# A change to a kernel

A Trainium2 kernel in raw Bass. Each change is traced through the code before it is run; then its result is given, and at the end why.

## The inputs

The reference program's inputs, by name, type and shape:

~~~text
L0_attn_x: float32 [16, 512, 128]
L0_attn_w_q: float32 [128, 128]
L0_attn_w_k: float32 [128, 32]
L0_attn_w_v: float32 [128, 32]
L0_attn_w_o: float32 [128, 128]
L0_ffn_Wr: float32 [8, 128]
L0_ffn_br: float32 [8]
L0_ffn_W1: float32 [8, 512, 128]
L0_ffn_b1: float32 [8, 512]
L0_ffn_W2: float32 [8, 128, 512]
L0_ffn_b2: float32 [8, 128]
L0_ffn_gamma: float32 [128]
L0_ffn_beta: float32 [128]
~~~

## The kernel

This version passes the check below. Parts that the changes do not touch are left out, as marked.

~~~python
import numpy as np
import concourse.bass as bass
from concourse import mybir
from contextlib import ExitStack
BATCH, SEQ, D = 16, 512, 128
HEADS, KV, HD = 16, 4, 8
REP = HEADS // KV
E, F = 8, 512
P = 128
T = SEQ // P
FC = F // P
QK = (HEADS + KV) * HD
QKV = QK + KV * HD
CAP, EPS, THETA = 50.0, 1e-5, 10000.0
TERMS = 8
# ... lines 16 to 30 stand in the diff
LEAD = X_RING // 2
W_RING, B_RING = 4, 8
X_LOADS = 4
PICK_RING = 3
# ... lines 35 to 77 stand in the diff
        return ("scores", b, g, k)
    return ((("normalise_x", b + 1), s(0), s(1), "slot", ("y_transpose", b - 1, 2), s(2), "slot", ("exp", b, 0, 0),
             ("x_transpose", b + 1), s(3), ("pv", b - 1, 3, 0), "slot", s(4), ("pv", b - 1, 3, 1), "slot", ("exp", b, 0, 1),
# ... lines 81 to 87 left out
            (s(0), s(1), "slot", ("k_transpose", b + 1, 0), s(2), ("k_transpose", b + 1, 1), "slot", ("exp", b, 3, 0),
             ("q_transpose", b + 1, 0), s(3), ("y_transpose", b, 1), ("q_transpose", b + 1, 1), "slot", ("pv", b, 2, 0),
# ... lines 90 to 96 stand in the diff
        span = LAST_SLOT_STEP - FIRST_SLOT_STEP
        want = (NSLOT + LAG) * min(max(n + 1 - FIRST_SLOT_STEP, 0), span) // span
        count = want - slots_done
# ... lines 100 to 103 left out
        slots_done = want
        step = [part for part in step if part != "slot"]
        if not count:
            for u, k in ((0, 1), (1, 4)):
                step.remove(("exp", b, g, u))
                step.insert(step.index(("scores", b, g, k)) + 1, ("exp", b, g, u))
# ... lines 110 to 119 stand in the diff
        if n in COMBINE_AT:
            c = COMBINE_AT[n]
# ... lines 122 to 126 left out
        step += [("finish", c) for c in FINISH.get(n, ())]
        for part in step:
# ... lines 129 to 135 stand in the diff
ATTENTION = ("normalise_x", "scores", "y_transpose", "exp", "x_transpose", "pv", "qkv", "qk_rms", "y_tok", "split", "out_proj",
# ... lines 137 to 141 left out
def diag_slots():
    place = {}
    for pair in range(2):
        first, second = (0, 1) if pair == 0 else (3, 4)
# ... lines 146 to 152 left out
PLACE = diag_slots()
def build_program(nc, x, w_q, w_k, w_v, w_o, b1t, w1t, w2t, wrt, br, b2, gamma, beta, rope, out):
    f32 = mybir.dt.float32
    bf16 = mybir.dt.bfloat16
    i32 = mybir.dt.int32
    ALU = mybir.AluOpType
    ACT = mybir.ActivationFunctionType
    X = mybir.AxisListType.X
    ctx = ExitStack()
    with ctx:
        def sb(name, shape, dt=f32):
# ... lines 164 to 173 stand in the diff
        w_qkv = sb("w_qkv", [P, QKV])
        w_out = sb("w_out", [P, D])
# ... lines 176 to 183 left out
        ident_b = sb("ident_b", [P, P], bf16)
# ... lines 185 to 194 stand in the diff
        xnT = sb("xnT", [P, T * P])
        stats = [sb(f"stats{i}", [P, T, 6]) for i in range(2)]
# ... lines 197 to 212 left out
        yT = sb("yT", [P, T * P])
# ... lines 214 to 224 stand in the diff
            at = [0]
            def cut(n, dt=f32):
                v = of[:, at[0]:at[0] + n]
                at[0] += n
                assert at[0] <= of.shape[1], at[0]
# ... lines 230 to 249 stand in the diff
        cut = cuts()
        picked = [cut(T * PICKS * D).rearrange("p (t j d) -> p t j d", t=T, j=PICKS) for _ in range(PICK_RING)]
        c_mv = cut(TILES * 2).rearrange("p (t k) -> p t k", k=2)
        c_ve, c_rstd, c_tmp = (cut(TILES) for _ in range(3))
        zero_rows = probs[1][:, 0:ZERO_ROWS * DW]
        ps_score = [ctx.enter_context(nc.psum_tensor(f"ps_score{i}", [P, SLOT], f32)) for i in range(2)]
        ps_y = ctx.enter_context(nc.psum_tensor("ps_y", [P, SEQ], f32))
        ps_hid = ctx.enter_context(nc.psum_tensor("ps_hid", [P, F], f32))
# ... lines 258 to 270 stand in the diff
        ms_ready, rms_chain = sem("ms_ready"), sem("rms_chain")
        qkn_ready, rope_ready, rope_step = sem("qkn_ready"), sem("rope_ready"), sem("rope_step")
        rows_ready, split_ready = sem("rows_ready"), sem("split_ready")
        kq_ready, beta_added = sem("kq_ready"), sem("beta_added")
        score_full, score_free = sem("score_full"), sem("score_free")
        exp_done, mask_done = sem("exp_done"), sem("mask_done")
        pv_done, y_free = sem("pv_done"), sem("y_free")
        den_ready = sem("den_ready")
        xs_loaded = [sem(f"xs_loaded{i}") for i in range(X_RING)]
        w1_loaded = [sem(f"w1_loaded{i}") for i in range(W_RING)]
        w2_loaded = [sem(f"w2_loaded{i}") for i in range(W_RING)]
        hid_full, hid_free = sem("hid_full"), sem("hid_free")
        o_ready = sem("o_ready")
        o_stored = [sem(f"o_stored{i}") for i in range(O_RING)]
        picked_in = [sem(f"picked_in{i}") for i in range(PICK_RING)]
        ids_made = sem("ids_made")
# ... lines 287 to 293 stand in the diff
                pe.wait_ge(misc_free[n % MISC_RING], n // MISC_RING)
            return ps_misc[n % MISC_RING]
# ... lines 296 to 299 left out
        def freed(part):
            n = USE[part]
            return misc_free[n % MISC_RING], n // MISC_RING + 1
        roots = [part for part in ORDER if part[0] == "root"]
# ... lines 304 to 309 stand in the diff
        @block.sync
        def _(sp):
            def weights(pairs):
                for dst, src in pairs:
                    sp.dma_start(dst, src).then_inc(w_loaded, 16)
            for b in range(BATCH):
# ... lines 316 to 322 left out
                elif b == X_LOADS - 1:
                    weights(((wr_sb[:, :], wrt), (br_sb[:, :], br.rearrange("(o e) -> o e", o=1).broadcast_to([P, E])),
                             (cos2[:, :, :], rope[0].rearrange("(t p) d -> p t d", p=P)),
                             (sin2[:, :, :], rope[1].rearrange("(t p) d -> p t d", p=P)), (w_out[:, :], w_o),
                             (gb[:, 0, :], gamma.rearrange("(o e) -> o e", o=1).broadcast_to([P, D])),
# ... lines 328 to 344 stand in the diff
                sp.dma_start(w1_t[n % W_RING][:, :], w1t[:, bass.ds(e * F, F)]).then_inc(w1_loaded[n % W_RING], 16)
                sp.dma_start(b1_t[n % B_RING][:, :], b1t[:, bass.ds(e * FC, FC)]).then_inc(w1_loaded[n % W_RING], 16)
            def load_w2(n):
                e = sp.value_load(tile_e[0:1, n:n + 1], min_val=0, max_val=E - 1)
                sp.dma_start(w2_t[n % W_RING][:, :].rearrange("p (k d) -> p k d", d=D),
                             w2t[:, bass.ds(e * FC, FC), :]).then_inc(w2_loaded[n % W_RING], 16)
                sp.dma_start(b2_t[n % W_RING][:, :], b2[bass.ds(e, 1), :].broadcast_to([P, D])).then_inc(w2_loaded[n % W_RING], 16)
            def slot(s):
# ... lines 353 to 361 left out
                if m >= 0:
                    sp.wait_ge(o_ready, m + 1)
# ... lines 364 to 383 stand in the diff
                elif part == "picks":
# ... lines 385 to 391 stand in the diff
            nc.gpsimd.memset(before[:, :], 1.0).then_inc(consts_made, 1)
            nc.gpsimd.memset(ones_b[:, :], 1.0).then_inc(consts_made, 1)
            for i in range(2):
# ... lines 395 to 408 stand in the diff
            nc.gpsimd.affine_select(out=ident[:, :], in_=ident[:, :], compare_op=ALU.not_equal, fill=1.0, base=0,
                                    pattern=[[-1, P]], channel_multiplier=1).then_inc(consts_made, 1)
            nc.gpsimd.affine_select(out=before[:, :], in_=before[:, :], compare_op=ALU.is_gt, fill=0.0, base=0,
# ... lines 412 to 417 stand in the diff
                    v = probs[g % 2][:, s * SLOT:(s + 1) * SLOT]
# ... lines 419 to 424 left out
                    nc.gpsimd.affine_select(out=part, in_=part, compare_op=ALU.is_ge, fill=0.0, base=0,
# ... lines 426 to 445 stand in the diff
                elif part == "scatter":
                    scatter(*a)
# ... lines 448 to 450 left out
        def _(act):
# ... lines 452 to 459 stand in the diff
                nc.scalar.activation(probs[g % 2][:, k * SLOT:(k + 1) * SLOT], ps_score[(SLOTS * g + k) % 2][:, :],
# ... lines 461 to 466 left out
            def x_norm(c):
# ... lines 468 to 471 left out
                last.then_inc(act_xn, 1)
            def take_router(part):
                bank, free = drain(act, part)
# ... lines 475 to 481 stand in the diff
                    return
# ... lines 483 to 487 left out
            for item in ORDER:
                part, *a = item
                if part == "scores":
                    tanh(*a)
# ... lines 492 to 501 stand in the diff
                elif part == "slot":
                    hidden(*a)
        @block.tensor
        def _(pe):
            pe.wait_ge(consts_made, 12)
            def scores(b, g, k):
# ... lines 508 to 513 left out
                for (h, i), at in sorted(PLACE.items(), key=lambda it: (it[1] % 512, it[1])):
# ... lines 515 to 519 left out
                    rows = slice(ROWS * (head % 2), ROWS * (head % 2) + ROWS)
# ... lines 521 to 538 left out
            def four_transposes(bank, part):
                for t in range(T):
                    last = nc.tensor.transpose(bank[:, t * P:(t + 1) * P], part(t), ident[:, :])
                last.then_inc(misc_full, 1)
# ... lines 543 to 570 left out
            def k_transpose(item):
                _, b, which = item
                pe.wait_ge(rows_ready, b * 9 + 9)
                bank = fill(pe, item)[:, :].bitcast(bf16)
                for v in range(2):
                    for t in range(T):
                        at, pair = (v * T + t) * P, 2 * which + v
# ... lines 578 to 581 left out
            def q_transpose(item):
# ... lines 583 to 587 left out
                                               ident_b[:, :])
# ... lines 589 to 599 stand in the diff
                bank = fill(pe, item)
                for t in range(T):
                    last = nc.tensor.matmul(bank[:, t * E:(t + 1) * E], rxT[c % 2][:, t * P:(t + 1) * P], wr_sb[:, :],
# ... lines 603 to 628 stand in the diff
                s = item[1]
                bank = fill(pe, item)
                if s < NSLOT:
                    pe.wait_ge(xs_loaded[s % X_RING], 16 * (s // X_RING + 1))
# ... lines 633 to 685 left out
        def _(dve):
# ... lines 687 to 703 left out
            def row_stats(b):
# ... lines 705 to 708 left out
                for t in range(T):
                    V.bn_aggr(mv[:, b * T + t, :], stats[b % 2][:, t, :]).then_inc(aggr_done, 1)
            def row_root(item):
                _, b0, b1 = item
                base = roots.index(item) * (NEWTON + 1)
                v = slice(b0 * T, b1 * T)
                dve.wait_ge(aggr_done, b1 * T)
# ... lines 716 to 730 stand in the diff
                for t in range(T):
                    V.tensor_scalar(xn[:, t, :], x_res[:, (b * T + t) * D:(b * T + t + 1) * D],
                                    mv[:, b * T + t:b * T + t + 1, 0], rstd[:, b * T + t:b * T + t + 1],
                                    ALU.subtract, ALU.mult).then_inc(xn_ready, 1)
            def take(item, dst):
                bank, free = drain(dve, item)
                V.tensor_copy(dst, bank[:, :]).then_inc(free, 1)
            def take_qkv(item):
                _, b, half = item
# ... lines 740 to 742 left out
                bank, free = drain(dve, item)
# ... lines 744 to 826 left out
            def add_out(item):
                b = item[1]
                bank, free = drain(dve, item)
                v = x_res[:, b * T * D:(b + 1) * T * D]
                V.tensor_tensor(v, v, bank[:, :], ALU.add).then_inc(free, 1)
                dve.wait_ge(*freed(item))
                v = v.rearrange("p (t d) -> p t d", t=T)
                V.tensor_tensor(v, v, gb[:, 1, :].unsqueeze(1).broadcast_to([P, T, D]), ALU.add).then_inc(beta_added, 1)
            steps = [0]
            def link(ins):
# ... lines 837 to 871 stand in the diff
            def starts(item):
                bank, free = drain(dve, item)
                V.tensor_scalar(cnt_i, bank[:, 0:E], float(P - 1), None, ALU.add).then_inc(free, 1)
                dve.wait_ge(*freed(item))
# ... lines 876 to 882 left out
                assert a is incl
                link(V.tensor_tensor(start, incl, nt, ALU.subtract))
# ... lines 885 to 907 stand in the diff
                bank, free = drain(dve, item)
                if s < NSLOT:
                    last = V.tensor_copy(xsT[s % T_RING][:, :], bank[:, 0:P])
# ... lines 911 to 918 stand in the diff
                    dve.wait_ge(*freed(item))
                    V.tensor_tensor(o_row[m % O_RING][:, :], o_row[m % O_RING][:, :], xs[m % X_RING][:, 0:D], ALU.add).then_inc(o_ready, 1)
            def sum_picks(c):
                both = picked[c % PICK_RING]
# ... lines 923 to 938 stand in the diff
                    last = V.bn_aggr(c_mv[:, t, :], stats[0][:, t % T, :])
                last.then_inc(c_mv_ready, 1)
            def group_root(i):
                v = slice(GROUPS[i][0] * T, (GROUPS[i][-1] + 1) * T)
                base = i * (NEWTON + 1)
                dve.wait_ge(c_mv_ready, GROUPS[i][-1] + 1)
                V.tensor_scalar(c_ve[:, v], c_mv[:, v, 1], EPS, None, ALU.add).then_inc(c_chain, 1)
                dve.wait_ge(c_chain, base + 1)
                newton(c_chain, base + 1, c_ve[:, v], c_rstd[:, v], c_tmp[:, v])
            def finish(c):
                group = [c in group for group in GROUPS].index(True)
# ... lines 950 to 961 stand in the diff
                part, *a = item
                if part == "stats":
                    row_stats(*a)
# ... lines 965 to 971 stand in the diff
                elif part == "x_transpose":
# ... lines 973 to 989 left out
                    take(item, yT[:, :])
# ... lines 991 to 997 stand in the diff
                elif part == "top":
                    top(*a)
# ... lines 1000 to 1038 left out
~~~

## The check

Each version is built for the chip and then run in the instruction-level simulator with its race detector on. The run must end, and the outputs must be finite and agree with the reference within bounds. A version can fail by a data race, a semaphore race, a deadlock, NaN or inf, wrong values, a read of memory that it has not written, or a refusal by the build. The simulator fills memory that was never written with NaN and refuses most reads of bytes that still belong to an earlier tile.

## Change 1, to the kernel above

~~~diff
--- before.py
+++ after.py
@@ -16,15 +16,18 @@
 ROWS = TERMS * HD
 SLOT = 1024
 MASKS = 5
-DW = D + 2
+DW = D + 1
 SLOTS = 5
 TILES = BATCH * T
 PICKS = 2
-HALVES = 2
-HB = BATCH // HALVES
-HT = HB * T
-NT = HT * PICKS + E - 1
-NSLOT = HALVES * NT
+PARTS = [range(0, 4), range(4, 12), range(12, 16)]
+PART = [[c in part for part in PARTS].index(True) for c in range(BATCH)]
+HT = [len(part) * T for part in PARTS]
+NT = [n * PICKS + E - 1 for n in HT]
+FIRST_TILE = [sum(NT[:h]) for h in range(len(PARTS) + 1)]
+NSLOT = FIRST_TILE[-1]
+XT = max(HT)
+XB = XT // T
 LAG, H_LAG = 4, 2
 STEPS = BATCH * KV
 X_RING, O_RING = 9, 4
@@ -35,43 +38,45 @@
 W_LOADS = 10
 MISC_RING = 2
 T_RING = 3
-ZERO_ROWS, ZERO_DMAS = 9, 8
-assert ZERO_ROWS * ZERO_DMAS >= NT
+ZERO_ROWS = 9
+ZERO_DMAS = [-(-n // ZERO_ROWS) for n in NT]
 NEWTON = 11
-FIRST_SLOT_STEP, LAST_SLOT_STEP = 12, 55
-FIRST_SCATTER, SCATTERS_A_STEP = (3, 19), (8, 6)
-COMBINE_AT = {36 + 2 * c: c for c in range(HB)} | {56 + c: HB + c for c in range(HB)}
+FIRST_SLOT_STEP, LAST_SLOT_STEP = 7, 59
+SCATTER_STEPS = [(2, 6), (11, 20), (26, 40)]
+COMBINE_AT = {25 + 2 * c: c for c in range(4)} | {47 + 3 * k // 2: 4 + k for k in range(8)} | {60 + k: 12 + k for k in range(4)}
 GROUPS = [range(0, 4), range(4, 8), range(8, 12), range(12, 14), range(14, 16)]
-FINISH = {43: [0], 44: [1], 45: [2], 46: [3], 51: [4], 52: [5], 53: [6], 54: [7], 60: [8], 61: [9], 62: [10, 11], 63: [12, 13]}
+FINISH = {33: [0], 34: [1], 35: [2], 36: [3], 53: [4], 54: [5], 55: [6], 56: [7], 59: [8], 60: [9], 61: [10], 62: [11], 63: [12, 13]}
 def opening():
     rms = [("qk_rms", 0, k) for k in range(5)] + [("split", 0, k) for k in range(4)]
     out = [("stats", 0), ("stats", 1), ("root", 0, 2), ("normalise_x", 0), ("x_norm", 0), ("x_norm", 1), ("stats", 2),
-           ("x_transpose", 0), ("stats", 3), ("qkv", 0, 0), ("stats", 4), ("qkv", 0, 1), ("stats", 5), ("stats", 6), ("stats", 7),
-           ("root", 2, HB)]
+           ("x_transpose", 0), ("stats", 3), ("qkv", 0, 0), ("qkv", 0, 1),
+           ("root", 2, 4)]
     for k, part in enumerate(rms):
-        if k < HB:
+        if k < 4:
             out += [("router_transpose", k)]
-        if 1 <= k <= HB:
+        if 1 <= k <= 4:
             out += [("router", k - 1)]
         out += [part]
-        if k + 2 < HB:
+        if k + 2 < 4:
             out += [("x_norm", k + 2)]
     return out + [("k_transpose", 0, 0), ("k_transpose", 0, 1)] + [("q_transpose", 0, t) for t in range(T)]
 def router_extras():
     at = {n: [] for n in range(STEPS + KV)}
-    at[0] += [("top", 0)]
-    at[1] += [("count", 0), ("total", 0)]
-    at[2] += [("rank", 0)]
-    for c in range(HB, BATCH):
-        at[4 + (c - HB) // 2] += [("stats", c)]
-    at[8] += [("root", HB, BATCH)]
-    for c in range(HB, BATCH):
-        n = 12 + (c - HB) // 2
-        at[n - (c % 2 == 0)] += [("x_norm", c)]
-        at[n] += [("router_transpose", c)]
-        at[n + c % 2] += [("router", c)]
-    at[17] += [("top", 1)]
-    at[18] += [("count", 1), ("total", 1), ("rank", 1)]
+    def part(h, stats, norm, top):
+        for k, c in enumerate(PARTS[h]):
+            if h:
+                at[stats + k // 2] += [("stats", c)]
+                n = norm + k // 2
+                at[n - (k % 2 == 0)] += [("x_norm", c)]
+                at[n] += [("router_transpose", c)]
+                at[n + k % 2] += [("router", c)]
+        if h:
+            at[stats + (len(PARTS[h]) - 1) // 2] += [("root", PARTS[h][0], PARTS[h][-1] + 1)]
+        at[top] += [("top", h)]
+        at[top + 1] += [("count", h), ("total", h), ("rank", h)]
+    part(0, 0, 0, 0)
+    part(1, 1, 6, 10)
+    part(2, 17, 20, 23)
     return at
 def attention_step(b, g):
     def s(k):
@@ -90,7 +95,7 @@
              ("q_transpose", b + 1, 2), s(4), "slot", ("q_transpose", b + 1, 3), ("exp", b, 3, 1), ("pv", b, 2, 1)))[g]
 def make_order():
     out, extras = opening(), router_extras()
-    slots_done, scattered = 0, [0, 0]
+    slots_done = 0
     for n in range(STEPS + KV):
         b, g = n // KV, n % KV
         step = list(attention_step(b, g))
@@ -110,10 +115,10 @@
         more = extras[n]
         for k in reversed(range(len(more))):
             step.insert((2 * k + 1) * len(step) // (2 * len(more)), more[k])
-        for h in range(HALVES):
-            if n >= FIRST_SCATTER[h]:
-                more = [("scatter", h, k) for k in range(scattered[h], min(scattered[h] + SCATTERS_A_STEP[h], HT * PICKS))]
-                scattered[h] += len(more)
+        for h, (first, last) in enumerate(SCATTER_STEPS):
+            if first <= n < last:
+                todo = range(HT[h] * PICKS * (n - first) // (last - first), HT[h] * PICKS * (n + 1 - first) // (last - first))
+                more = [("scatter", h, k) for k in todo]
                 for u in (1, 0):
                     i = step.index(("exp", b, g, u)) + 1
                     step[i:i] = more[u * len(more) // 2:(u + 1) * len(more) // 2]
@@ -129,7 +134,7 @@
             if part[0] in ATTENTION and not 0 <= part[1] < BATCH:
                 continue
             out.append(part)
-    assert slots_done == NSLOT + LAG and scattered == [HT * PICKS] * 2
+    assert slots_done == NSLOT + LAG
     out += [("finish", c) for c in GROUPS[-1]]
     assert len(set(out)) == len(out)
     return out
@@ -164,10 +169,10 @@
             return ctx.enter_context(nc.sbuf_tensor(name, shape, dt))
         def sem(name):
             return ctx.enter_context(nc.semaphore(name))
-        rows_in = [nc.dram_tensor(f"rows_in{h}", [ZERO_DMAS * ZERO_ROWS * P, DW], f32).ap() for h in range(HALVES)]
-        rows_out = [nc.dram_tensor(f"rows_out{h}", [PICKS * (HT * P + ZERO_ROWS * P), D], f32).ap() for h in range(HALVES)]
+        rows_in = [nc.dram_tensor(f"rows_in{h}", [ZERO_DMAS[h] * ZERO_ROWS * P, DW], f32).ap() for h in range(len(PARTS))]
+        rows_out = [nc.dram_tensor(f"rows_out{h}", [PICKS * XT * P + ZERO_ROWS * P, D], f32).ap() for h in range(len(PARTS))]
         x_res = sb("x_res", [P, BATCH * T * D])
-        xn_half = sb("xn_half", [P, HT, DW])
+        xn_half = sb("xn_half", [P, XT, DW])
         u = xn_half[:, :, 0:D]
         w1_t = [sb(f"w1_t{i}", [P, F]) for i in range(W_RING)]
         w2_t = [sb(f"w2_t{i}", [P, F]) for i in range(W_RING)]
@@ -185,10 +190,10 @@
         before = sb("before", [P, P], bf16)
         ones_b = sb("ones_b", [P, 1], bf16)
         rev_e = sb("rev_e", [P, E])
-        slot_nr = sb("slot_nr", [P, NT])
+        slot_nr = sb("slot_nr", [P, max(NT)])
         mv = sb("mv", [P, TILES, 2])
         rstd = sb("rstd", [P, TILES])
-        shift = sb("shift", [P, HT])
+        shift = sb("shift", [P, HT[0]])
         ve = sb("ve", [P, TILES])
         nr_tmp = sb("nr_tmp", [P, TILES])
         xn = sb("xn", [P, T, D])
@@ -214,11 +219,10 @@
         weight = sb("weight", [P, TILES])
         slot_i = sb("slot_i", [P, PICKS, TILES], i32)
         tile_e = sb("tile_e", [P, NSLOT], i32)
-        tile_rev = sb("tile_rev", [P, NSLOT])
+        token = sb("token", [P, XT], i32)
         xsT = [sb(f"xsT{i}", [P, P]) for i in range(T_RING)]
         hT = [sb(f"hT{i}", [P, F]) for i in range(T_RING)]
         o_row = [sb(f"o_row{i}", [P, D]) for i in range(O_RING)]
-        o_idx = [sb(f"o_idx{i}", [P, 1], i32) for i in range(O_RING)]
         xs = [sb(f"xs{i}", [P, DW]) for i in range(X_RING)]
         space = sb("space", [P, 3456])
         def cuts(of=space):
@@ -230,20 +234,29 @@
                 return v if dt == f32 else v.bitcast(dt)
             return cut
         cut = cuts()
-        lg = cut(HT * E).rearrange("p (t e) -> p t e", e=E)
-        both = cut(2 * HT * E)
-        lg2 = both[:, 0:HT * E].rearrange("p (t e) -> p t e", e=E)
-        r_tmp = both[:, HT * E:2 * HT * E].rearrange("p (t e) -> p t e", e=E)
-        rank = both.rearrange("p (e c) -> p e c", e=E)
-        oh_b = cut(PICKS * HT * E // 2, bf16).rearrange("p (e c) -> p e c", e=E)
+        lg_all = cut(XT * E)
+        both = cut(2 * XT * E)
+        oh_all = cut(PICKS * XT * E // 2, bf16)
         tot_b = cut(E * P // 2, bf16).rearrange("p (e c) -> p e c", e=E)
-        cmp = cut((E - 1) * NT).rearrange("p (e n) -> p e n", e=E - 1)
-        tile_f = cut(NT)
-        m12 = cut(PICKS * HT).rearrange("p (j t) -> p j t", j=PICKS)
-        r_idx = cut(HT)
-        gap = cut(HT)
-        gap_e = cut(HT)
-        slot_f = cut(PICKS * HT).rearrange("p (j t) -> p j t", j=PICKS)
+        cmp_all = cut((E - 1) * max(NT))
+        tile_all = cut(max(NT))
+        m12_all = cut(PICKS * XT)
+        r_idx_all = cut(XT)
+        gap_all = cut(XT)
+        gap_e_all = cut(XT)
+        slot_all = cut(PICKS * XT)
+        def routing(h):
+            n = HT[h]
+            views = dict(lg=lg_all[:, 0:n * E].rearrange("p (t e) -> p t e", e=E),
+                         lg2=both[:, 0:n * E].rearrange("p (t e) -> p t e", e=E),
+                         r_tmp=both[:, n * E:2 * n * E].rearrange("p (t e) -> p t e", e=E),
+                         rank=both[:, 0:PICKS * n * E].rearrange("p (e c) -> p e c", e=E),
+                         oh_b=oh_all[:, 0:PICKS * n * E].rearrange("p (e c) -> p e c", e=E),
+                         cmp=cmp_all[:, 0:(E - 1) * NT[h]].rearrange("p (e n) -> p e n", e=E - 1),
+                         tile_f=tile_all[:, 0:NT[h]], m12=m12_all[:, 0:PICKS * n].rearrange("p (j t) -> p j t", j=PICKS),
+                         r_idx=r_idx_all[:, 0:n], gap=gap_all[:, 0:n], gap_e=gap_e_all[:, 0:n],
+                         slot_f=slot_all[:, 0:PICKS * n].rearrange("p (j t) -> p j t", j=PICKS))
+            return views
         nt, inc1, inc2, start = (cut(E) for _ in range(4))
         cnt_i = cut(E, i32)
         rxT = [cut(T * P) for _ in range(2)]
@@ -258,13 +271,13 @@
         ps_misc = [ctx.enter_context(nc.psum_tensor(f"ps_misc{i}", [P, 512], f32)) for i in range(MISC_RING)]
         x_loaded = [sem(f"x_loaded{i}") for i in range(X_LOADS)]
         w_loaded, consts_made = sem("w_loaded"), sem("consts_made")
-        zeroed, zero_made = [sem(f"zeroed{i}") for i in range(HALVES)], sem("zero_made")
+        zeroed, zero_made = [sem(f"zeroed{i}") for i in range(len(PARTS))], sem("zero_made")
         stat_done, aggr_done, ln_chain = sem("stat_done"), sem("aggr_done"), sem("ln_chain")
-        shift_ready, act_xn, dve_xn, router_xn = sem("shift_ready"), sem("act_xn"), sem("dve_xn"), sem("router_xn")
+        shift_ready, act_xn, dve_xn = sem("shift_ready"), sem("act_xn"), sem("dve_xn")
         route, gap_ready, gap_exp, slots_ready = sem("route"), sem("gap_ready"), sem("gap_exp"), sem("slots_ready")
         onehot_ready, tot_ready = sem("onehot_ready"), sem("tot_ready")
-        scattered = [sem(f"scattered{i}") for i in range(HALVES)]
-        tile_e_ready = sem("tile_e_ready")
+        scattered = [[sem(f"scattered{i}_{j}") for j in range(PICKS)] for i in range(len(PARTS))]
+        tile_e_ready, routed = sem("tile_e_ready"), sem("routed")
         xn_ready = sem("xn_ready")
         misc_full, misc_free = sem("misc_full"), [sem(f"misc_free{i}") for i in range(MISC_RING)]
         qk_ready, sq_ready = sem("qk_ready"), sem("sq_ready")
@@ -287,7 +300,7 @@
         parted, summed, c_stats, c_mv_ready = sem("parted"), sem("summed"), sem("c_stats"), sem("c_mv_ready")
         c_chain = sem("c_chain")
         fin_chain, combined = sem("fin_chain"), sem("combined")
-        out_stored = sem("out_stored")
+        out_stored = [sem(f"out_stored{i}") for i in range(XB)]
         def fill(pe, part):
             n = USE[part]
             if n >= MISC_RING:
@@ -304,6 +317,10 @@
         def root_done(c):
             k = [r[1] <= c < r[2] for r in roots].index(True)
             return (k + 1) * (NEWTON + 1)
+        def tile_part(n):
+            return [n < first for first in FIRST_TILE[1:]].index(True)
+        def region(c):
+            return c * T % XT
         def finished(c):
             return [part[1] for part in ORDER if part[0] == "finish"].index(c) + 1
         block = ctx.enter_context(nc.Block())
@@ -328,17 +345,22 @@
                              (gb[:, 1, :], beta.rearrange("(o e) -> o e", o=1).broadcast_to([P, D]))))
             sp.wait_ge(zero_made, 2)
             span = P * ZERO_ROWS
-            for h in range(HALVES):
-                for n in range(ZERO_DMAS):
+            for h in range(len(PARTS)):
+                for n in range(ZERO_DMAS[h]):
                     sp.dma_start(rows_in[h][n * span:(n + 1) * span, :].rearrange("(p r) d -> p (r d)", r=ZERO_ROWS),
                                  zero_rows).then_inc(zeroed[h], 16)
             def load_rows(n):
-                if n % NT == 0:
-                    sp.wait_ge(scattered[n // NT], 16 * HT * PICKS)
-                sp.dma_start(xs[n % X_RING][:, :], rows_in[n // NT][n % NT * P:(n % NT + 1) * P, :]).then_inc(xs_loaded[n % X_RING], 16)
+                h = tile_part(n)
+                if n == FIRST_TILE[h]:
+                    for j in range(PICKS):
+                        sp.wait_ge(scattered[h][j], 16 * HT[h])
+                if n >= X_RING:
+                    sp.wait_ge(o_stored[(n - X_RING) % O_RING], 16 * ((n - X_RING) // O_RING + 1))
+                k = n - FIRST_TILE[h]
+                sp.dma_start(xs[n % X_RING][:, :], rows_in[h][k * P:(k + 1) * P, :]).then_inc(xs_loaded[n % X_RING], 16)
             def load_w1(n):
-                if n % NT == 0:
-                    sp.wait_ge(tile_e_ready, 2 * (n // NT + 1))
+                if n in FIRST_TILE:
+                    sp.wait_ge(tile_e_ready, tile_part(n) + 1)
                 if n >= W_RING:
                     sp.wait_ge(hid_full, n - W_RING + 1)
                 e = sp.value_load(tile_e[0:1, n:n + 1], min_val=0, max_val=E - 1)
@@ -364,20 +386,22 @@
                 if s < NSLOT:
                     load_w2(s)
             def picks(c):
-                if c % HB == 0:
-                    done = NT * (c // HB + 1)
+                h = PART[c]
+                if c == PARTS[h][0]:
                     for k in range(O_RING):
-                        sp.wait_ge(o_stored[k], 16 * len(range(k, done, O_RING)))
+                        sp.wait_ge(o_stored[k], 16 * len(range(k, FIRST_TILE[h + 1], O_RING)))
+                if c == 0:
+                    sp.wait_ge(routed, len(PARTS))
                 if c >= PICK_RING:
                     sp.wait_ge(summed, c - PICK_RING + 1)
-                rows = PICKS * T * P
+                rows, c0 = PICKS * T * P, c - PARTS[h][0]
                 sp.dma_start(picked[c % PICK_RING],
-                             rows_out[c // HB][c % HB * rows:(c % HB + 1) * rows, :].rearrange("(t p j) d -> p t j d", p=P, j=PICKS))\
+                             rows_out[h][c0 * rows:(c0 + 1) * rows, :].rearrange("(t p j) d -> p t j d", p=P, j=PICKS))\
                     .then_inc(picked_in[c % PICK_RING], 16)
             def finish(c):
                 sp.wait_ge(combined, finished(c))
                 sp.dma_start(out[c].rearrange("(t p) d -> p t d", p=P),
-                             u[:, c % HB * T:(c % HB + 1) * T, :]).then_inc(out_stored, 16)
+                             u[:, region(c):region(c) + T, :]).then_inc(out_stored[c % XB], 16)
             for part, *a in ORDER:
                 if part == "slot":
                     slot(a[0])
@@ -385,7 +409,8 @@
                     picks(a[0])
                 elif part == "finish":
                     finish(a[0])
-            sp.wait_ge(out_stored, 16 * BATCH)
+            for k in range(XB):
+                sp.wait_ge(out_stored[k], 16 * len(range(k, BATCH, XB)))
         @block.gpsimd
         def _(pool):
             nc.gpsimd.memset(ident[:, :], 0.0).then_inc(consts_made, 1)
@@ -395,14 +420,12 @@
                 nc.gpsimd.memset(v_aug[i][:, :, :, :], 0.0).then_inc(consts_made, 1)
             nc.gpsimd.iota(rev_e[:, :], pattern=[[-1, E]], base=E, channel_multiplier=0,
                            allow_small_or_imprecise_dtypes=True).then_inc(consts_made, 1)
-            nc.gpsimd.iota(slot_nr[:, :], pattern=[[1, NT]], base=0, channel_multiplier=0,
+            nc.gpsimd.iota(slot_nr[:, :], pattern=[[1, max(NT)]], base=0, channel_multiplier=0,
                            allow_small_or_imprecise_dtypes=True).then_inc(consts_made, 1)
-            nc.gpsimd.iota(xn_half[:, :, D], pattern=[[PICKS * P, HT]], base=0, channel_multiplier=PICKS,
-                           allow_small_or_imprecise_dtypes=True).then_inc(ids_made, 1)
+            nc.gpsimd.iota(token[:, :], pattern=[[PICKS * P, XT]], base=0, channel_multiplier=PICKS).then_inc(ids_made, 1)
             pool.wait_ge(zero_made, 1)
-            nc.gpsimd.iota(zero_rows.rearrange("p (r d) -> p r d", d=DW)[:, :, D], pattern=[[PICKS, ZERO_ROWS]],
-                           base=PICKS * HT * P, channel_multiplier=PICKS * ZERO_ROWS,
-                           allow_small_or_imprecise_dtypes=True).then_inc(zero_made, 1)
+            nc.gpsimd.iota(zero_rows.rearrange("p (r d) -> p r d", d=DW)[:, :, D].bitcast(i32), pattern=[[1, ZERO_ROWS]],
+                           base=PICKS * XT * P, channel_multiplier=ZERO_ROWS).then_inc(zero_made, 1)
             pool.wait_ge(consts_made, 7)
             for i in range(2):
                 nc.gpsimd.memset(v_aug[i][:, :, :, HD:HD + 1], 1.0).then_inc(consts_made, 1)
@@ -412,6 +435,7 @@
                                     pattern=[[1, P]], channel_multiplier=-1).then_inc(consts_made, 1)
             pool.wait_ge(consts_made, 11)
             nc.gpsimd.tensor_copy(ident_b[:, :], ident[:, :]).then_inc(consts_made, 1)
+            ids = [1]
             def mask(b, g, unit):
                 pool.wait_ge(exp_done, (b * 4 + g) * 2 + (unit + 1))
                 for s in (0, 1) if unit == 0 else (2, 3, 4):
@@ -426,20 +450,30 @@
                                             pattern=[[0, n] for n in part.shape[1:-1]] + [[1, P]], channel_multiplier=-1)\
                         .then_inc(mask_done, 1)
             def scatter(h, n):
+                j, t = n // HT[h], n % HT[h]
                 if n == 0:
                     pool.wait_ge(slots_ready, h + 1)
-                    pool.wait_ge(zeroed[h], 16 * ZERO_DMAS)
-                    pool.wait_ge(router_xn, h + 1)
-                    pool.wait_ge(ids_made, 1)
-                t, j = h * HT + n // PICKS, n % PICKS
+                    pool.wait_ge(zeroed[h], 16 * ZERO_DMAS[h])
+                if t == 0:
+                    first = region(PARTS[h][0])
+                    if j:
+                        pool.wait_ge(scattered[h][j - 1], 16 * HT[h])
+                    for k, part in enumerate((range(0, min(HT[h], XT - first)), range(XT - first, HT[h]))):
+                        if len(part):
+                            at = (first + part[0]) % XT
+                            nc.gpsimd.tensor_scalar(xn_half[:, at:at + len(part), D].bitcast(i32), token[:, part[0]:part[-1] + 1],
+                                                    float(j), None, ALU.add).then_inc(ids_made, 1)
+                            ids[0] += 1
+                    pool.wait_ge(ids_made, ids[0])
+                t += PARTS[h][0] * T
                 pool.indirect_dma_start(rows_in[h], bass.IndirectOffsetOnAxis(ap=slot_i[:, j, t:t + 1], axis=0),
-                                        xn_half[:, t % HT, :], None).then_inc(scattered[h], 16)
+                                        xn_half[:, t % XT, :], None).then_inc(scattered[h][j], 16)
             def slot(s):
                 m = s - LAG
                 if m >= 0:
                     pool.wait_ge(o_ready, m + 1)
-                    pool.indirect_dma_start(rows_out[m // NT], bass.IndirectOffsetOnAxis(ap=o_idx[m % O_RING][:, :], axis=0),
-                                            o_row[m % O_RING][:, :], None).then_inc(o_stored[m % O_RING], 16)
+                    pool.indirect_dma_start(rows_out[tile_part(m)],
+                                            bass.IndirectOffsetOnAxis(ap=xs[m % X_RING][:, D:DW].bitcast(i32), axis=0), o_row[m % O_RING][:, :], None).then_inc(o_stored[m % O_RING], 16)
             for part, *a in ORDER:
                 if part == "exp":
                     mask(*a)
@@ -452,8 +486,8 @@
             def tanh(b, g, k):
                 n = b * 4 + g
                 if n == 1 and k == 0:
-                    for h in range(HALVES):
-                        act.wait_ge(zeroed[h], 16 * ZERO_DMAS)
+                    for h in range(len(PARTS)):
+                        act.wait_ge(zeroed[h], 16 * ZERO_DMAS[h])
                 act.wait_ge(score_full, n * SLOTS + (k + 1))
                 if k == 0 and n >= 2:
                     act.wait_ge(pv_done, n - 1)
@@ -475,7 +509,7 @@
                 nc.scalar.activation(rxT[part[1] % 2], bank[:, :], ACT.Copy).then_inc(free, 1)
             def gap_exponent(h):
                 act.wait_ge(gap_ready, h + 1)
-                nc.scalar.activation(gap_e, gap, ACT.Exp).then_inc(gap_exp, 1)
+                nc.scalar.activation(routing(h)["gap_e"], routing(h)["gap"], ACT.Exp).then_inc(gap_exp, 1)
             def hidden(s):
                 m = s - H_LAG
                 if not 0 <= m < NSLOT:
@@ -492,10 +526,10 @@
                 elif part == "exp":
                     exp(*a)
                 elif part == "x_norm":
-                    if a[0] < HB:
+                    if PART[a[0]] == 0:
                         x_norm(*a)
                 elif part == "router_transpose":
-                    if a[0] < HB:
+                    if PART[a[0]] == 0:
                         take_router(item)
                 elif part == "count":
                     gap_exponent(*a)
@@ -589,11 +623,11 @@
                 last.then_inc(misc_full, 1)
             def router_transpose(item):
                 c = item[1]
-                if c < HB:
+                if PART[c] == 0:
                     pe.wait_ge(act_xn, c + 1)
                 else:
-                    pe.wait_ge(dve_xn, (c - HB + 1) * T)
-                four_transposes(fill(pe, item), lambda t: xn_half[:, (c * T + t) % HT, 0:D])
+                    pe.wait_ge(dve_xn, (c - len(PARTS[0]) + 1) * T)
+                four_transposes(fill(pe, item), lambda t: xn_half[:, region(c) + t, 0:D])
             def router(item):
                 c = item[1]
                 pe.wait_ge(*freed(("router_transpose", c)))
@@ -603,26 +637,28 @@
                                             start=(t == 0), stop=True, skip_group_check=True)
                 last.then_inc(misc_full, 1)
             def count(item):
-                pe.wait_ge(onehot_ready, PICKS * (item[1] + 1))
+                h = item[1]
+                pe.wait_ge(onehot_ready, PICKS * (h + 1))
                 bank = fill(pe, item)
                 for e in range(E):
-                    last = nc.tensor.matmul(bank[0:PICKS * HT, e:e + 1], oh_b[:, e, :], ones_b[:, :], start=(e == 0), stop=True,
-                                            skip_group_check=True)
+                    last = nc.tensor.matmul(bank[0:PICKS * HT[h], e:e + 1], routing(h)["oh_b"][:, e, :], ones_b[:, :],
+                                            start=(e == 0), stop=True, skip_group_check=True)
                 last.then_inc(misc_full, 1)
             def total(item):
+                n = PICKS * HT[item[1]]
                 pe.wait_ge(*freed(("count", item[1])))
                 bank = fill(pe, item)
                 for e in range(E):
-                    last = nc.tensor.matmul(bank[:, e:e + 1], tot_b[0:PICKS * HT, e, :], ones_b[0:PICKS * HT, :], start=(e == 0), stop=True,
+                    last = nc.tensor.matmul(bank[:, e:e + 1], tot_b[0:n, e, :], ones_b[0:n, :], start=(e == 0), stop=True,
                                             skip_group_check=True)
                 last.then_inc(misc_full, 1)
             def rank_rows(item):
                 bank = fill(pe, item)
-                c = PICKS * HT
-                nc.tensor.matmul(bank[:, :].rearrange("p (e c) -> p e c", e=E), before[:, :], oh_b[:, :, :],
+                n = PICKS * HT[item[1]]
+                nc.tensor.matmul(bank[:, 0:E * n].rearrange("p (e c) -> p e c", e=E), before[:, :], routing(item[1])["oh_b"],
                                  start=True, stop=False, skip_group_check=True)
                 for e in range(E):
-                    last = nc.tensor.matmul(bank[:, e * c:(e + 1) * c], tot_b[0:c, e, :], before[0:c, 0:c],
+                    last = nc.tensor.matmul(bank[:, e * n:(e + 1) * n], tot_b[0:n, e, :], before[0:n, 0:n],
                                             start=False, stop=True, skip_group_check=True)
                 last.then_inc(misc_full, 1)
             def slot(item):
@@ -716,15 +752,17 @@
                 V.tensor_scalar(ve[:, v], mv[:, v, 1], EPS, None, ALU.add).then_inc(ln_chain, 1)
                 dve.wait_ge(ln_chain, base + 1)
                 newton(ln_chain, base + 1, ve[:, v], rstd[:, v], nr_tmp[:, v])
-                if b1 <= HB:
+                if PART[b0] == 0:
                     dve.wait_ge(ln_chain, base + 1 + NEWTON)
                     V.scalar_tensor_tensor(shift[:, v], mv[:, v, 0], -1.0, rstd[:, v], ALU.mult, ALU.mult).then_inc(shift_ready, 1)
             def x_norm(c):
-                if c == HB:
-                    dve.wait_ge(scattered[0], 16 * HT * PICKS)
+                for j in range(PICKS):
+                    if c >= XB:
+                        dve.wait_ge(scattered[PART[c - XB]][j], 16 * HT[PART[c - XB]])
                 dve.wait_ge(ln_chain, root_done(c))
-                for t in range(c * T, (c + 1) * T):
-                    V.tensor_scalar(xn_half[:, t - HT, 0:D], x_res[:, t * D:(t + 1) * D], mv[:, t:t + 1, 0], rstd[:, t:t + 1],
+                for t in range(T):
+                    v = c * T + t
+                    V.tensor_scalar(xn_half[:, region(c) + t, 0:D], x_res[:, v * D:(v + 1) * D], mv[:, v:v + 1, 0], rstd[:, v:v + 1],
                                     ALU.subtract, ALU.mult).then_inc(dve_xn, 1)
             def normalise(b):
                 dve.wait_ge(ln_chain, root_done(b))
@@ -837,35 +875,36 @@
                 ins.then_inc(route, 1)
                 steps[0] += 1
                 dve.wait_ge(route, steps[0])
-            by_e = [P, HT, E]
-            rev = rev_e[:, :].unsqueeze(1).broadcast_to(by_e)
             def take_logits(item):
                 c = item[1]
                 bank, free = drain(dve, item)
-                t = c % HB * T
-                V.tensor_tensor(lg[:, t:t + T, :], bank[:, 0:T * E].rearrange("p (t e) -> p t e", e=E),
+                t = (c - PARTS[PART[c]][0]) * T
+                V.tensor_tensor(lg_all[:, t * E:(t + T) * E].rearrange("p (t e) -> p t e", e=E),
+                                bank[:, 0:T * E].rearrange("p (t e) -> p t e", e=E),
                                 br_sb[:, :].unsqueeze(1).broadcast_to([P, T, E]), ALU.add).then_inc(free, 1)
             def top(h):
                 for back in range(2):
-                    dve.wait_ge(*freed(("router", (h + 1) * HB - 1 - back)))
+                    dve.wait_ge(*freed(("router", PARTS[h][-1] - back)))
                 if h:
                     dve.wait_ge(gap_exp, h)
-                logits = lg
+                n, r = HT[h], routing(h)
+                by_e = [P, n, E]
+                rev = rev_e[:, :].unsqueeze(1).broadcast_to(by_e)
+                logits, lg2, r_tmp, m12, r_idx = r["lg"], r["lg2"], r["r_tmp"], r["m12"], r["r_idx"]
                 for j in range(PICKS):
                     link(V.tensor_reduce(m12[:, j, :], logits, X, ALU.max))
                     link(V.tensor_tensor(r_tmp, logits, m12[:, j, :].unsqueeze(2).broadcast_to(by_e), ALU.is_equal))
                     link(V.tensor_tensor(r_tmp, r_tmp, rev, ALU.mult))
                     link(V.tensor_reduce(r_idx, r_tmp, X, ALU.max))
                     link(V.tensor_tensor(r_tmp, rev, r_idx.unsqueeze(2).broadcast_to(by_e), ALU.is_equal))
-                    V.tensor_copy(oh_b[:, :, j * HT:(j + 1) * HT], r_tmp.rearrange("p t e -> p e t")).then_inc(onehot_ready, 1)
+                    V.tensor_copy(r["oh_b"][:, :, j * n:(j + 1) * n], r_tmp.rearrange("p t e -> p e t")).then_inc(onehot_ready, 1)
                     if j == 0:
-                        V.tensor_copy(xn_half[:, :, D + 1], r_idx).then_inc(router_xn, 1)
                         link(V.scalar_tensor_tensor(lg2.rearrange("p t e -> p (t e)"), r_tmp.rearrange("p t e -> p (t e)"),
-                                                    -1e30, lg.rearrange("p t e -> p (t e)"), ALU.mult, ALU.add))
+                                                    -1e30, logits.rearrange("p t e -> p (t e)"), ALU.mult, ALU.add))
                         logits = lg2
-                V.tensor_tensor(gap, m12[:, 1, :], m12[:, 0, :], ALU.subtract).then_inc(gap_ready, 1)
+                V.tensor_tensor(r["gap"], m12[:, 1, :], m12[:, 0, :], ALU.subtract).then_inc(gap_ready, 1)
             def spread_count(item):
-                n = PICKS * HT
+                n = PICKS * HT[item[1]]
                 bank, free = drain(dve, item)
                 V.tensor_copy(tot_b[0:n], bank[0:n, 0:E].unsqueeze(2).broadcast_to([n, E, P])).then_inc(free, 1)
             incl = inc2
@@ -885,23 +924,23 @@
                 link(V.tensor_scalar(start, start, float(P), None, ALU.mult))
             def place_rows(item):
                 h = item[1]
+                n, r = HT[h], routing(h)
                 bank, free = drain(dve, item)
-                v = slice(h * HT, (h + 1) * HT)
-                V.tensor_tensor(rank, bank[:, :].rearrange("p (e c) -> p e c", e=E),
-                                start.unsqueeze(2).broadcast_to([P, E, PICKS * HT]), ALU.add).then_inc(free, 1)
+                v = slice(PARTS[h][0] * T, PARTS[h][0] * T + n)
+                V.tensor_tensor(r["rank"], bank[:, 0:PICKS * n * E].rearrange("p (e c) -> p e c", e=E),
+                                start.unsqueeze(2).broadcast_to([P, E, PICKS * n]), ALU.add).then_inc(free, 1)
                 dve.wait_ge(*freed(item))
-                link(V.tensor_tensor(rank, rank, oh_b, ALU.mult))
-                link(V.tensor_reduce(slot_f.rearrange("p j t -> p (j t)"), rank.rearrange("p e c -> p c e"), X, ALU.add))
-                V.tensor_copy(slot_i[:, :, v], slot_f).then_inc(slots_ready, 1)
-                n = slice(h * NT, (h + 1) * NT)
-                link(V.tensor_tensor(cmp, slot_nr[:, :].unsqueeze(1).broadcast_to([P, E - 1, NT]),
-                                     incl[:, 0:E - 1].unsqueeze(2).broadcast_to([P, E - 1, NT]), ALU.is_ge))
-                link(V.tensor_reduce(tile_f, cmp.rearrange("p e n -> p n e"), X, ALU.add))
-                V.tensor_scalar(tile_rev[:, n], tile_f, -1.0, float(E), ALU.mult, ALU.add).then_inc(tile_e_ready, 1)
-                V.tensor_copy(tile_e[:, n], tile_f).then_inc(tile_e_ready, 1)
+                link(V.tensor_tensor(r["rank"], r["rank"], r["oh_b"], ALU.mult))
+                link(V.tensor_reduce(r["slot_f"].rearrange("p j t -> p (j t)"), r["rank"].rearrange("p e c -> p c e"), X, ALU.add))
+                V.tensor_copy(slot_i[:, :, v], r["slot_f"]).then_inc(slots_ready, 1)
+                k = NT[h]
+                link(V.tensor_tensor(r["cmp"], slot_nr[:, 0:k].unsqueeze(1).broadcast_to([P, E - 1, k]),
+                                     incl[:, 0:E - 1].unsqueeze(2).broadcast_to([P, E - 1, k]), ALU.is_ge))
+                link(V.tensor_reduce(r["tile_f"], r["cmp"].rearrange("p e n -> p n e"), X, ALU.add))
+                V.tensor_copy(tile_e[:, FIRST_TILE[h]:FIRST_TILE[h + 1]], r["tile_f"]).then_inc(tile_e_ready, 1)
                 dve.wait_ge(gap_exp, h + 1)
-                link(V.tensor_scalar(weight[:, v], gap_e, 1.0, None, ALU.add))
-                link(V.reciprocal(weight[:, v], weight[:, v]))
+                link(V.tensor_scalar(weight[:, v], r["gap_e"], 1.0, None, ALU.add))
+                V.reciprocal(weight[:, v], weight[:, v]).then_inc(routed, 1)
             def slot(item):
                 s = item[1]
                 m = s - LAG
@@ -911,8 +950,6 @@
                 if m >= 0:
                     if m >= O_RING:
                         dve.wait_ge(o_stored[m % O_RING], 16 * (m // O_RING))
-                    V.scalar_tensor_tensor(o_idx[m % O_RING][:, :], xs[m % X_RING][:, D + 1:D + 2], tile_rev[:, m:m + 1],
-                                           xs[m % X_RING][:, D:D + 1], ALU.not_equal, ALU.add)
                     last = V.tensor_tensor(o_row[m % O_RING][:, :], bank[:, P:2 * P], b2_t[m % W_RING][:, :], ALU.add)
                 last.then_inc(free, 1)
                 if m >= 0:
@@ -923,16 +960,20 @@
                 dve.wait_ge(picked_in[c % PICK_RING], 16 * (c // PICK_RING + 1))
                 V.tensor_tensor(both[:, :, 0, :], both[:, :, 0, :], both[:, :, 1, :], ALU.subtract).then_inc(parted, 1)
                 dve.wait_ge(parted, c + 1)
-                if c == HB:
-                    dve.wait_ge(out_stored, 16 * HB)
+                for h in range(PART[c] + 1, len(PARTS)):
+                    if any(region(k) == region(c) for k in PARTS[h] if k - XB < c):
+                        for j in range(PICKS):
+                            dve.wait_ge(scattered[h][j], 16 * HT[h])
+                if c >= XB:
+                    dve.wait_ge(out_stored[c % XB], 16 * (c // XB))
                 tiles = range(c * T, (c + 1) * T)
                 for t in tiles:
-                    last = V.scalar_tensor_tensor(u[:, t % HT, :], both[:, t % T, 0, :], weight[:, t:t + 1], both[:, t % T, 1, :],
+                    last = V.scalar_tensor_tensor(u[:, t % XT, :], both[:, t % T, 0, :], weight[:, t:t + 1], both[:, t % T, 1, :],
                                                   ALU.mult, ALU.add)
                 last.then_inc(summed, 1)
                 dve.wait_ge(summed, c + 1)
                 for t in tiles:
-                    last = V.bn_stats(stats[0][:, t % T, :], u[:, t % HT, :])
+                    last = V.bn_stats(stats[0][:, t % T, :], u[:, t % XT, :])
                 last.then_inc(c_stats, 1)
                 dve.wait_ge(c_stats, c + 1)
                 for t in tiles:
@@ -950,12 +991,12 @@
                 dve.wait_ge(c_chain, (group + 1) * (NEWTON + 1))
                 dve.wait_ge(beta_added, c + 1)
                 for t in range(c * T, (c + 1) * T):
-                    v = u[:, t % HT, :]
+                    v = u[:, t % XT, :]
                     last = V.scalar_tensor_tensor(v, v, c_mv[:, t:t + 1, 0], gb[:, 0, :], ALU.subtract, ALU.mult)
                 last.then_inc(fin_chain, 1)
                 dve.wait_ge(fin_chain, finished(c))
                 for t in range(c * T, (c + 1) * T):
-                    v = u[:, t % HT, :]
+                    v = u[:, t % XT, :]
                     last = V.scalar_tensor_tensor(v, v, c_rstd[:, t:t + 1], x_res[:, t * D:(t + 1) * D], ALU.mult, ALU.add)
                 last.then_inc(combined, 1)
             for item in ORDER:
@@ -965,7 +1006,7 @@
                 elif part == "root":
                     row_root(item)
                 elif part == "x_norm":
-                    if a[0] >= HB:
+                    if PART[a[0]] > 0:
                         x_norm(*a)
                 elif part == "normalise_x":
                     normalise(*a)
@@ -991,7 +1032,7 @@
                 elif part == "out_proj":
                     add_out(item)
                 elif part == "router_transpose":
-                    if a[0] >= HB:
+                    if PART[a[0]] > 0:
                         take(item, rxT[a[0] % 2])
                 elif part == "router":
                     take_logits(item)
~~~

### Trace

1. Hunks in order.
- Constants: `DW` 130→129; two halves become `PARTS` of 4, 8 and 4 batches. `HT`=[16,32,16], `NT`=[39,71,39], `FIRST_TILE`=[0,39,110,149], `NSLOT`=149, `XT`=32, `XB`=8.
- Schedule: `ZERO_DMAS`=[5,8,5], slots in steps 7..58, `SCATTER_STEPS`, `COMBINE_AT`, `FINISH`, opening and extras per part.
- `make_order`: scatters spread by fraction, inserted after `exp` 1 and `exp` 0.
- Memory: `rows_in`, `rows_out`, `xn_half`, `slot_nr`, `shift`, `token`; `tile_rev` and `o_idx` go; routing views by part.
- Semaphores: `scattered[h][j]`, `zeroed` by part, `out_stored[8]`, new `routed`; `router_xn` goes.
- SP: `load_rows`, `load_w1`, `picks`, `finish` waits. Pool: integer ids, id column rewritten per pick, scatter index taken from `xs`.
- ACT and PE: views and part tests. DVE: `x_norm` waits, `top`, `place_rows`, `slot`, combine waits, `finish` indices.

2. Space region: 256+512+256+512+497+71+64+32+32+32+64+32+8+1024 = 3392 columns, under 3456. The picked cuts take 3072+128+3·64 = 3392. Both fit.

3. Row ids. `token[p,t]` = 256t+2p, plus j, so at most 8191. Zero rows hold 8192+9p+r, at most 9343; `rows_out` has 8192+1152 = 9344 rows. In bounds. Do ids repeat inside one output scatter? 128 consecutive padding rows differ modulo 1152, so no. Tiles m and m+9 can share padding ids; DVE waits for `o_stored` of m+5 before it writes `o_row` for m+9, and had waited for m's store before m+4. Ordered.

4. Is the id column rewritten under a running scatter? Inside a part, `pool.wait_ge(scattered[h][j - 1], 16 * HT[h])` closes it. For part 1, tiles 0..15 were part 0's. `slots_ready` ≥ 2 follows DVE `x_norm(8)`, which waits for both `scattered[0]` counts. For part 2, tiles 16..31 were used by batches 4..7, and `x_norm(12)` waits for both `scattered[1]` counts. Memory is safe; whether those waits can be met is taken up in step 7.

5. Does `u` overwrite rows still being scattered? The new loop's test `k - XB < c` with equal region needs k ≡ c mod 8, k > c and k < c+8, so it never holds. For c=0 DVE itself has already waited for `scattered[1]` in `x_norm(12)`. For c=4, SP's `picks(4)` needs stores up to tile 109, hence PE slot 113, hence SP's `load_rows(113)` and before it `load_rows(110)`, which waits for `scattered[2]`. Then `picked_in` carries the order to DVE. Closed.

6. `weight` is read after a reciprocal that is no longer linked. The Trainium skill's Vector engine page warns that a read after a write on that engine needs a semaphore. SP waits `routed` ≥ 3 before `picks(0)`, and DVE waits for `picked_in`, so the semaphore path exists.

7. Can the `scattered` waits in `x_norm` be met? Part 0: `(2, 6)` puts 32 scatters in steps 2..5; `x_norm(8)` has k=4, n=6+2=8, even, so step 7. Met. Part 1: `(11, 20)` gives steps 11..19. Step 19 takes `64*8//9`=56 up to 64: scatters 56..63, all j=1. Four go after `("exp", 4, 3, 0)` and four after `("exp", 4, 3, 1)`. Part 2 is `part(2, 17, 20, 23)`: c=12 gives n=20, and `at[n - (c % 2 == 0)]` is `at[19]`. So `x_norm(12)` stands in step 19, the very step with the last scatters.

8. Position inside step 19 (b=4, g=3). `extras[19]` holds only `x_norm(12)` (statistics and root are at 17 and 18), so it is inserted at `len(step) // 2`. Without slots the step is s0, s1, k_transpose 0, s2, k_transpose 1, exp 0, q_transpose 0, s3, y_transpose, q_transpose 1, pv, q_transpose 2, s4, q_transpose 3, exp 1, pv: 16 items. The slot count is 153·13//52 − 153·12//52 = 38−36 = 2, so about 18 items and index 9. The lines that place the slots are left out, but any placement at the marked places leaves `x_norm(12)` near s3 or y_transpose, well before s4 and exp 1.

9. What does DVE wait for there? `dve.wait_ge(scattered[PART[c - XB]][j], 16 * HT[PART[c - XB]])` with c=12 means `scattered[1][1]` ≥ 512. Scatters 60..63 come after `exp` 1 in `ORDER`, and Pool walks `ORDER`: before them it runs `mask(4, 3, 1)`, which waits for `exp_done` ≥ 40. Until then the semaphore can reach only 16·28 = 448.

10. Could ACT still finish that `exp` without DVE? Mask unit 1 covers scores 2, 3 and 4, so `exp` 1 needs s4; ACT's `tanh` for it waits for `score_full` ≥ 19·5+5 = 100. PE must issue s4. Between the position of `x_norm(12)` and s4, PE has y_transpose, q_transpose 1 and q_transpose 2, and perhaps a slot, each using a `ps_misc` bank. `fill` waits for `misc_free[n % MISC_RING]` ≥ `n // MISC_RING` with two banks.

11. Who frees those banks? ACT's loop handles only scores, exp, x_norm, router_transpose, count and slot. Pool cannot read PSUM, as the PSUM page of the Trainium skill states. DVE drains y_transpose, and the other drains are its as well. With DVE stopped, y_transpose and q_transpose 1 can at most fill both banks, and the third fill waits for DVE to drain the first. If insertion lands just after y_transpose, its drain precedes the block, but q_transpose 1, a slot at the marked place after it, and q_transpose 2 are again three fills. Only if no slot were kept there would that late position leave two; yet index 8 or 9 of 16 to 18 items likely stands at or before y_transpose.

12. The cycle: DVE `x_norm(12)` → last four scatters on Pool → `mask(4, 3, 1)` → ACT exp → s4 on PE → a misc bank → DVE. No timing breaks it, since each engine runs its own list in order. The former schedule scattered half 0 in steps 3..10 and had `x_norm(8)` in step 11, so it had no such cycle.

13. Remaining places. Part 1's `top` at step 10 follows `router(11)` in the list, and part 2's `top` at 23 follows router 15 at 22. The final `out_stored` waits count 2 each for 8 semaphores. The new GpSimd `tensor_scalar` touches SBUF only, with ids below 2^24, so it is exact.

14. Weighing: steps 2 to 6 and 13 close, with no memory fault found. Steps 7 to 12 give a circular wait on every schedule at step 19, before any output is produced. The residual doubt is the left-out slot placement. The forecast is a deadlock.

Verdict before the run: it deadlocks (chance of passing: 7 in 100).

### Result

The version deadlocked.

~~~text
DeadlockException: Deadlock detected!
simulate(): machine quiescent with 15 timeline(s) still parked — deadlock:
  Core 0: DVE waits for PL, PL waits for DVE.
  Core 0: DVE is stuck at I-18149 (EventSemaphore, just before kernel.py:765): scattered1_1 (Sem125) is 448 and must be >= 512. PL I-7334 (DMACopy, kernel.py:469) would add 16, but 
~~~

## Trying a fix

Steps 7 to 12 found it: DVE is parked in `x_norm(12)` with `scattered1_1` at 448 of 512, step 9's figure; the message is cut before PL's own wait. Every part 1 scatter must precede step 19, so the pair `(11, 20)` is the fault.

~~~diff
--- before.py
+++ after.py
@@ -43,5 +43,5 @@
 NEWTON = 11
 FIRST_SLOT_STEP, LAST_SLOT_STEP = 7, 59
-SCATTER_STEPS = [(2, 6), (11, 20), (26, 40)]
+SCATTER_STEPS = [(2, 6), (11, 19), (26, 40)]
 COMBINE_AT = {25 + 2 * c: c for c in range(4)} | {47 + 3 * k // 2: 4 + k for k in range(8)} | {60 + k: 12 + k for k in range(4)}
 GROUPS = [range(0, 4), range(4, 8), range(8, 12), range(12, 14), range(14, 16)]
~~~

Steps 11 to 18 now carry eight scatters each, 64 in all, before `x_norm(12)` in `ORDER`. This also helps SP: 153·12//52 = 35 slots precede step 19, so `load_rows(39)` likely falls at slot 35, inside it; moving only `x_norm(12)` would leave that wait. The remaining risk is a later circle that this one hid, such as `picks(0)` waiting for `routed` from step 24, since its exact place is left out. Chance of passing: 77 in 100.

The patched version passed the check.

The run bears out the cause: with `(11, 19)` the check passes (the patched version was not run on a chip). The patch cures the fault by placing the scatters before the wait, and gives up spreading them over nine steps. "must precede step 19" is false: it is enough that they stand before `x_norm(12)`, so moving `x_norm(12)` past the last of them would break this circle too. The forecast guessed at left-out lines for `load_rows(39)` and `picks(0)`: no run shown tests what the first would do if only `x_norm(12)` moved, and the run that passed shows that the second closes no circle in the patched schedule.

## Why change 1 failed

The rule comes from the code: each engine runs its list in order, so a wait must not precede, on its own engine, work that the awaited signal depends on. Before the change, the whole scatter of half 0 stood in steps ahead of the `x_norm` that waited for it. A chip would hang too: the Trainium skill's page on hangs names unsatisfiable semaphore waits as a cause (not run).

The trace in hindsight. Steps 7 to 9 decided it, and the order they find holds, but one number in step 8 is false: 153·12//52 is 35, not 36, so step 19 gets 38−35 = 3 slots, not 2. The step then has 19 items and `len(step) // 2` is still 9, so the forecast stands.

Steps 10 to 12 are incomplete. They lead Pool back to DVE through ACT and PE and leave out Pool's direct wait in a slot, `pool.wait_ge(o_ready, m + 1)`, likely the edge behind "PL waits for DVE". Steps 8, 10 and 11 rest on left-out slot placement, and step 11 also on left-out drains; its closing case is a guess. The deadlock settles the doubt of step 14 about that placement. The patched version passed with the scatters moved and the slots untouched, which fits the order found in steps 7 to 9 but does not tell Pool's two ways back to DVE apart.

To carry over. When a schedule is moved and a wait on one engine guards a buffer that another engine's DMAs still read, find both in the shared order list and check that the last DMA counted stands before the wait, or that nothing ahead of that DMA needs, even through other engines, work that the waiting engine does after the wait.
